# A change to a kernel

A Trainium2 kernel in Tile for eight cores. Each change is traced through the code before it is run; then its result is given, and at the end why.

## The inputs

From the reference program:

~~~python
kernel_name = 'mk_sandwich_d1_jaxref_r4_25b501'
~~~

The reference program's inputs, by name, type and shape, before any split over the cores:

~~~text
L0_attn_hidden_states: bfloat16 [16, 512, 256]
L0_attn_Wq: bfloat16 [256, 256]
L0_attn_bq: bfloat16 [256]
L0_attn_Wk: bfloat16 [256, 256]
L0_attn_bk: bfloat16 [256]
L0_attn_Wv: bfloat16 [256, 256]
L0_attn_bv: bfloat16 [256]
L0_ffn_ln_gamma: bfloat16 [256]
L0_ffn_ln_beta: bfloat16 [256]
L0_ffn_abel_w: bfloat16 [256, 256]
L0_ffn_abel_b: bfloat16 [256]
L0_ffn_moe_gate_w: bfloat16 [256, 8]
L0_ffn_moe_gate_b: bfloat16 [8]
L0_ffn_ew1: bfloat16 [8, 256, 512]
L0_ffn_eb1: bfloat16 [8, 512]
L0_ffn_ew2: bfloat16 [8, 512, 256]
L0_ffn_eb2: bfloat16 [8, 256]
L0_ffn_gens: bfloat16 [3, 256, 256]
L0_ffn_gc_w: bfloat16 [512, 1]
L0_ffn_gc_b: bfloat16 [1]
~~~

## The kernel

This version passes the check below. Parts that the changes do not touch are left out, as marked.

~~~python
import heapq
from contextlib import ExitStack
import concourse.bass as bass
import concourse.tile as tile
from concourse import mybir
BF = mybir.dt.bfloat16
F32 = mybir.dt.float32
F32R = mybir.dt.float32r
I32 = mybir.dt.int32
A = mybir.ActivationFunctionType
OP = mybir.AluOpType
PSUM = bass.MemoryType.PSUM
X = mybir.AxisListType.X
EPS = 1e-5
NSQ = 3
NT = 15
CORES = [list(range(8))]
# ... lines 18 to 35 left out
def kernel(tc, ins, outs):
    with ExitStack() as st:
        v = build(tc, ins, outs, st)
        with ExitStack() as fs:
            flag = ffn(v, fs, True)
        with tc.If(flag > 0):
            with ExitStack() as fs:
                ffn(v, fs, False)
def build(tc, ins, outs, st):
# ... lines 45 to 49 left out
    cp = st.enter_context(tc.tile_pool(name="const", bufs=1))
    wp = st.enter_context(tc.tile_pool(name="work", bufs=2))
# ... lines 52 to 77 left out
    gidx = nc.sync.snap(pid % 3, min_val=0, max_val=2)
    nc.sync.dma_start(out=gens[:], in_=W["ffn_gens"][bass.ds(gidx, 1)].rearrange("g (k p) d -> p (g k) d", p=128))
    load_x(1, nc.sync)
    load_x0(1, nc.sync)
    abw = cp.tile([128, 2, 264], BF, name="abw")
    nc.sync.dma_start(out=abw[:, :, 0:256], in_=W["ffn_abel_w"].rearrange("(k p) d -> p k d", p=128))
    nc.sync.dma_start(out=abw[:, :, 256:264], in_=W["ffn_moe_gate_w"].rearrange("(k p) d -> p k d", p=128))
    rowb = cp.tile([128, 264], BF, name="rowb")
    dve.memset(rowb[:], 0.0)
    nc.sync.dma_start(out=rowb[0:1, 0:256], in_=W["ffn_abel_b"].rearrange("(o d) -> o d", o=1))
    nc.sync.dma_start(out=rowb[0:1, 256:264], in_=W["ffn_moe_gate_b"].rearrange("(o d) -> o d", o=1))
    gcb = cp.tile([128, 256], BF, name="gcb")
    nc.sync.dma_start(out=gcb[:], in_=W["ffn_gc_w"].rearrange("d o -> o d")[:, 0:256].broadcast_to([128, 256]))
    gcbias = cp.tile([128, 1], BF, name="gcbias")
    nc.sync.dma_start(out=gcbias[:], in_=W["ffn_gc_b"].rearrange("(o d) -> o d", o=1).broadcast_to([128, 1]))
    eb2 = cp.tile([8, 256], BF, name="eb2")
    nc.sync.dma_start(out=eb2[:], in_=W["ffn_eb2"][:, :])
    w1 = cp.tile([128, 8, 2, 512], BF, name="w1")
    w2 = cp.tile([128, 8, 4, 256], BF, name="w2")
    for g in range(4):
        es = slice(2 * g, 2 * g + 2)
        nc.sync.dma_start(out=w1[:, es], in_=W["ffn_ew1"][es].rearrange("e (k p) h -> p e k h", p=128))
        nc.sync.dma_start(out=w2[:, es], in_=W["ffn_ew2"][es].rearrange("e (c p) d -> p e c d", p=128))
    zs = nc.dram_tensor("moe_zs", [NT * 128, 256], BF)
    ys = nc.dram_tensor("moe_ys", [NT * 128, 256], F32)
    ident = cp.tile([128, 128], BF, name="ident")
    pool.memset(ident[:], 0.0)
    pool.affine_select(out=ident[:], in_=ident[:], compare_op=OP.not_equal, fill=1.0, base=0,
                       pattern=[[-1, 128]], channel_multiplier=1)
    onesr = cp.tile([1, 128], BF, name="onesr")
    dve.memset(onesr[:], 1.0)
# ... lines 109 to 111 left out
    dve.memset(epst[:], EPS)
    nc.sync.dma_start(out=zs[:, :].rearrange("(s p) d -> p s d", p=128),
                      in_=dz[:, 0:256].unsqueeze(1).broadcast_to([128, NT, 256]))
    ps = st.enter_context(ExitStack())
    apl = ps.enter_context(tc.tile_pool(name="apl", bufs=1))
    scp = ps.enter_context(tc.tile_pool(name="scp", bufs=3, space=PSUM))
    ctp = ps.enter_context(tc.tile_pool(name="ctp", bufs=1, space=PSUM))
    gnp = ps.enter_context(tc.tile_pool(name="gnp", bufs=1, space=PSUM))
    gb = lambda n: gnp.tile([128, 512], F32, name=n, tag="genb")
    gbh = lambda n: gnp.tile([128, 1024], BF, name=n, tag="genb")
    sct = lambda n: scp.tile([128, 2, 512], F32, name=n, tag="sc")
    ctref = [ctp.tile([128, 512], F32, name="ct", tag="ct")]
    def warm(n, cols=512):
        p = sct("warm")
        for _ in range(n):
            pe.matmul(p[:, 0, 0:cols], lhsT=dz[:, 0:128], rhs=dz[:, 0:cols], start=True, stop=True)
    def warm_ct(n):
        for _ in range(n):
# ... lines 130 to 147 left out
    neghalf = cp.tile([128, 4], F32, name="neghalf")
    pool.memset(neghalf[:], -0.5)
# ... lines 150 to 163 left out
    def pool_setup2():
# ... lines 165 to 173 left out
        pool.affine_select(out=tri[:], in_=tri[:], compare_op=OP.is_gt, fill=0.0, base=0,
# ... lines 175 to 179 left out
    def prow(dst, var):
        tv = wp.tile([128, 4], F32, name="rs_e")
        pool.tensor_scalar(tv[:], var, EPS, None, op0=OP.add)
        pool.tensor_tensor(dst, tv[:], neghalf[:], op=OP.pow)
    def stats(src, n, name):
        bn = wp.tile([128, 4, 6], F32, name="bn")
        mv = wp.tile([128, 4, 2], F32, name="mv_" + name)
        for t in range(n):
            dve.bn_stats(bn[:, t, :], src(t))
        for t in range(n):
            dve.bn_aggr(mv[:, t, :], bn[:, t, :])
        return mv
# ... lines 192 to 195 left out
    vecT = cp.tile([128, 48], F32, name="vecT")
    vecb = cp.tile([128, 2], F32, name="vecb")
    gam = lambda k: vecT[:, k:k + 1]
    bet = lambda k: vecT[:, 2 + k:3 + k]
    eb1T = lambda e, c: vecT[:, 10 + e * 4 + c:11 + e * 4 + c]
    def xn_apply(b, t, mv, r, eng):
        eng.tensor_scalar(xn[b][:, t, :], xs[:, b, t, :], mv[:, t, 0:1], r[:, t:t + 1], op0=OP.subtract, op1=OP.mult)
    def q_evac(b, m, par, c0, n, p):
        dve.tensor_scalar(qT[b][:, par, m, c0:c0 + n], p, vecb[:, m:m + 1], qmask[:, par:par + 1], op0=OP.add, op1=OP.mult)
    def qk_mm(b, m, i, c0, n, p):
        for k in range(2):
            pe.matmul(p, lhsT=wT[:, i, k, m * 128:(m + 1) * 128], rhs=xnT[b][:, k, c0:c0 + n], start=(k == 0), stop=(k == 1))
# ... lines 208 to 237 left out
    for b in range(2):
        for m in range(2):
            for par in range(2):
                for i in range(6):
                    units.append(dict(b=b, m=m, par=par, pc=i // 2, js=(2 * (i % 2), 2 * (i % 2) + 1), first=i == 0, last=i == 5))
    for i, u in enumerate(units):
        u["pb"] = pbuf[i % NP]
    def scores(us):
        lists = []
        for u in us:
            u["sc"] = sct("sc")
            for s, j in enumerate(u["js"]):
                lists.append([(u, s, j) + q for q in PIECES[u["pc"]]])
        for i in range(4):
            for lst in lists:
                if i < len(lst):
                    u, s, j, kt, c0, c1, o = lst[i]
                    b, m, par = u["b"], u["m"], u["par"]
                    pe.matmul(u["sc"][:, s, o:o + c1 - c0], lhsT=kT[b][32 * j:32 * j + 32, m, kt * 128:(kt + 1) * 128],
                              rhs=qT[b][32 * j:32 * j + 32, par, m, c0:c1], start=True, stop=True)
    def expo(u):
        act.activation(u["pb"][:, 1:19, :].rearrange("p (s c) w -> p s (c w)", s=2)[:, :, 0:512],
                       u["sc"][:], A.Exp, scale=0.25)
    def pv(u):
# ... lines 262 to 266 left out
        for s, j in enumerate(u["js"]):
# ... lines 268 to 277 left out
    x2 = [cp.tile([128, 4, 256], F32, name=f"x2_{b}") for b in range(2)]
    zT = [cp.tile([128, 2, 512], BF, name=f"zT{b}") for b in range(2)]
    sc1 = [cp.tile([128, 4, 2], F32, name=f"sc1_{b}") for b in range(2)]
    WT = [cp.tile([8, 512], BF, name=f"WT{b}") for b in range(2)]
    Wd = [cp.tile([128, 4, 8], F32, name=f"Wd{b}") for b in range(2)]
    def mid(b, gb, gbh, routed):
        split = False
        mv = stats(lambda t: ctxn[b][:, t, :], 4, "ln2")
        r = wp.tile([128, 4], F32, name="r_ln2")
        prow(r[:], mv[:, :, 1])
        yield 3.4
        for t in range(4):
            if split and t > 1:
                pool.tensor_scalar(x2[b][:, t, :], ctxn[b][:, t, :], r[:, t:t + 1], None, op0=OP.mult)
                pool.tensor_tensor(x2[b][:, t, :], x2[b][:, t, :], xs[:, b, t, :], op=OP.add)
            else:
                dve.scalar_tensor_tensor(x2[b][:, t, :], ctxn[b][:, t, :], r[:, t:t + 1], xs[:, b, t, :],
                                         op0=OP.mult, op1=OP.add)
        dve.scalar_tensor_tensor(sc1[b][:, :, 1], mv[:, :, 0], -1.0, r[:], op0=OP.mult, op1=OP.mult)
        yield 2.8 if split else 1.5
        mv2 = stats(lambda t: x2[b][:, t, :], 4, "ln3")
        r2 = wp.tile([128, 4], F32, name="r2")
        v2 = wp.tile([128, 4], F32, name="v2")
        pool.tensor_scalar(v2[:], mv2[:, :, 1], 1.0 + EPS, EPS * EPS, op0=OP.mult, op1=OP.add)
        pool.tensor_tensor(r2[:], v2[:], neghalf[:], op=OP.pow)
        yield 2.5
        z = wp.tile([128, 4, 256], BF, name="z")
        for t in range(4):
            (pool if split and t > 1 else dve).tensor_scalar(z[:, t, :], x2[b][:, t, :], mv2[:, t, 0:1], r2[:, t:t + 1],
                                                             op0=OP.subtract, op1=OP.mult)
        prow(sc1[b][:, :, 0], mv2[:, :, 1])
        yield 2.8 if split else 1.6
        tp = gbh("ztp")
# ... lines 311 to 313 left out
        for k in range(2):
            dve.tensor_scalar(zT[b][:, k, :], tp[:, k * 512:k * 512 + 512], gam(k), bet(k), op0=OP.mult, op1=OP.add)
        yield 2.0
        lg = gb("lg")
        for t in range(4):
            o = lg[:, t * 8:t * 8 + 8]
            for k in range(2):
                pe.matmul(o, lhsT=zT[b][:, k, t * 128:(t + 1) * 128], rhs=abw[:, k, 256:264], start=(k == 0), stop=False)
            pe.matmul(o, lhsT=onesq[:], rhs=rowb[:, 256:264], start=False, stop=True)
# ... lines 323 to 331 left out
        dve.tensor_tensor(d[:], mx[:, :, 1], mx[:, :, 0], op=OP.subtract)
        dve.tensor_scalar(d[:], d[:], -80.0, None, op0=OP.max)
        dx = wp.tile([128, 4], F32, name="dx")
        pool.tensor_tensor(dx[:], ebase[:], d[:], op=OP.pow)
        ww = wp.tile([128, 4, 2], F32, name="ww")
        s = wp.tile([128, 4], F32, name="ds")
# ... lines 338 to 344 left out
        if routed:
            yield from route(z, oh, gb)
# ... lines 347 to 351 left out
        dve.tensor_tensor(Wd[b][:], ohw[:, :, 0, :], ohw[:, :, 1, :], op=OP.add)
        dve.tensor_copy(Wb[b][:], Wd[b][:])
        if routed:
            dve.tensor_copy(w0[:], ww[:])
    def w_transpose(b, gbh):
        wt_ps = gbh("wt_ps")
        for t in range(4):
            pe.transpose(wt_ps[0:8, t * 128:(t + 1) * 128], Wb[b][:, t, :], ident[:])
        dve.tensor_copy(WT[b][:], wt_ps[0:8, 0:512])
    Wb = [cp.tile([128, 4, 8], BF, name=f"Wb{b}") for b in range(2)]
    w0 = cp.tile([128, 4, 2], F32, name="w0")
    slot = cp.tile([128, 4, 2], I32, name="slot")
    ovexp = cp.tile([1, 8], I32, name="ovexp")
    zg = cp.tile([128, NT - 4, 256], BF, name="zg")
# ... lines 366 to 368 left out
    zgT = cp.tile([128, 2, (NT + 1) * 128], BF, name="zgT")
    def route(z, oh, gb):
# ... lines 371 to 381 left out
        r3 = rk[:, 0:32].rearrange("p (t e) -> p t e", e=8)
# ... lines 383 to 387 left out
        ov = wp.tile([128, 8], F32, name="ov")
        dve.tensor_reduce(ov[:], gt[:], axis=X, op=OP.add)
        dve.tensor_tensor(rb[:], r3, bc(base8), op=OP.add)
        end = wp.tile([128, 8], F32, name="end")
        dve.tensor_tensor_scan(end[:], ones8[:], ov[:], 0.0, op0=OP.mult, op1=OP.add)
        dl = wp.tile([128, 8], F32, name="dl")
        dve.tensor_tensor(dl[:], end[:], ov[:], op=OP.subtract)
        dve.scalar_tensor_tensor(dl[:], dl[:], 128.0, off8[:], op0=OP.mult, op1=OP.add)
        pos = wp.tile([128, 4, 8], F32, name="pos")
        dve.scalar_tensor_tensor(pos[:], r3, 128.0, bc(dl), op0=OP.is_ge, op1=OP.mult)
# ... lines 398 to 402 left out
        dve.tensor_copy(slot[:], sf[:])
        prev = []
        for k in range(2):
            for t in range(4):
                i = pool.indirect_dma_start(out=zs[:, :], out_offset=bass.IndirectOffsetOnAxis(ap=slot[:, t, k:k + 1], axis=0),
# ... lines 408 to 410 left out
                prev.append(i.ins.name)
        zv = zs[:, :].rearrange("(s p) d -> p s d", p=128)
        for g in range(1, 4):
            n = min(4, NT - 4 * g)
            nc.sync.dma_start(out=zg[:, 4 * g - 4:4 * g - 4 + n, :], in_=zv[:, 4 * g:4 * g + n, :])
        rr = wp.tile([128, 4, 4], F32, name="rr")
        dve.scalar_tensor_tensor(rr[:], M[:, :, 0:4], -1000.0, r3[:, :, 0:4], op0=OP.mult, op1=OP.add)
# ... lines 418 to 423 left out
        dve.tensor_scalar(ovexp[:], oe[:], 7.0, None, op0=OP.min)
# ... lines 425 to 430 left out
    def gathered0(gb, i, eng):
# ... lines 432 to 436 left out
        for k in range(2):
            dst = zgT[:, k, 256 * i:256 * i + 256]
            if eng[k] is dve:
                dve.tensor_scalar(dst, p[:, k * 256:k * 256 + 256], gam(k), bet(k), op0=OP.mult, op1=OP.add)
            else:
                act.activation(dst, p[:, k * 256:k * 256 + 256], A.Identity, scale=gam(k), bias=bet(k))
    def gathered(gbh):
        for g in range(1, 4):
            n = min(4, NT - 4 * g)
            tp = gbh("zgtp")
            for k in range(2):
                for s in range(n):
                    pe.transpose(tp[:, k * 512 + s * 128:k * 512 + (s + 1) * 128], zg[:, 4 * g - 4 + s, k * 128:(k + 1) * 128], ident[:])
            dve.tensor_scalar(zgT[:, 0, g * 512:g * 512 + n * 128], tp[:, 0:n * 128], gam(0), bet(0), op0=OP.mult, op1=OP.add)
            act.activation(zgT[:, 1, g * 512:g * 512 + n * 128], tp[:, 512:512 + n * 128], A.Identity, scale=gam(1), bias=bet(1))
# ... lines 452 to 457 left out
    epl = ps.enter_context(tc.tile_pool(name="epl", bufs=1))
# ... lines 459 to 473 left out
    def expm_local(NSQ, gb, gbh, et):
# ... lines 475 to 479 left out
        tp = gbh("gtp")
# ... lines 481 to 484 left out
        dve.tensor_copy(vecT[:], tp[:, 512:560])
# ... lines 486 to 511 left out
        dve.tensor_tensor(F[0][:], p, P1[:], op=OP.add)
        dve.scalar_tensor_tensor(P1T[:], A2T[:], Y2, BT[:], op0=OP.mult, op1=OP.add)
        yield
        p = prod(gb, E[:], DT[:])
        dve.tensor_tensor(FT[0][:], p, P1T[:], op=OP.add)
        yield
        for s in range(NSQ):
            a, n = s % 2, (s + 1) % 2
            if s < NSQ - 1:
                p = prod(gb, FT[a][:], F[a][:])
                dve.scalar_tensor_tensor(F[n][:], F[a][:], 2.0, p, op0=OP.mult, op1=OP.add)
                yield
            p = prod(gb, F[a][:], FT[a][:])
            dve.scalar_tensor_tensor(FT[n][:], FT[a][:], 2.0, p, op0=OP.mult, op1=OP.add)
            yield
        R = FT[NSQ % 2]
        for k in range(2):
            blk = R[:, k * 256 + k * 128:k * 256 + k * 128 + 128]
            dve.tensor_tensor(blk, blk, ident[:], op=OP.add)
        half = act.snap((act.partition_id() // 3) % 2, min_val=0, max_val=1)
        act.activation(mine[:, 0:256].unsqueeze(1), R[:].rearrange("p (k c) -> p k c", k=2)[:, bass.ds(half, 1), :], A.Copy)
        act.activation(mine[:, 256:260], chk[:], A.Copy)
        with tc.collective(replica_groups=CORES, shared_outs=[ex_all[:]], sems=1) as cc:
            (recv,) = cc.sems
            cc.remote_dma_broadcast_einops(ex_all[:], mine[:], remote_sem=recv, repeat="R p f -> S p R f")
            cc.wait_inc(recv, 16, acquire=[ex_all[:]])
    def expm_join(gb, et, fast):
        ET = lambda g: ex_all[:, g:g + 4:3, 0:256]
        E2, G = et("jE2"), et("jG")
        p = gb("ex_ps")
        for k in range(2):
            for o in range(2):
                pe.matmul(p[:, k * 256 + o * 128:k * 256 + o * 128 + 128], lhsT=ET(2)[:, o, k * 128:(k + 1) * 128],
                          rhs=identf[:], start=True, stop=True)
        dve.tensor_copy(E2[:], p[:])
        yield
        if fast:
            judge(gb)
            yield
        v = gcf
        for g in (2, 1, 0):
            p = gb("ex_ps")
            for m in range(2):
                for k in range(2):
                    pe.matmul(p[:, 2 * m:2 * m + 2], lhsT=ET(g)[:, k, m * 128:(m + 1) * 128], rhs=v[:, 2 * k:2 * k + 2],
                              start=(k == 0), stop=(k == 1))
            if g:
                v = wp.tile([128, 4], F32R, name=f"jv{g}")
                dve.tensor_copy(v[:], p[:, 0:4])
            else:
                pv_ = p[:, 0:4].rearrange("p (k a) -> p k a", a=2)[:, :, 0:1]
                dve.tensor_copy(Rx[:, :, 256:257], pv_)
                dve.tensor_tensor(Rx[:, :, 257:258], pv_, Rx[:, :, 256:257], op=OP.subtract)
            yield
            if g:
                p = prod(gb, ET(g - 1), E2[:] if g == 2 else G[:])
                if g == 2:
                    dve.tensor_copy(G[:], p)
                else:
                    dve.tensor_copy(Rx[:, :, 0:256], k_(p))
                yield
    gcf = cp.tile([128, 4], F32R, name="gcf")
    bad = cp.tile([2, 1], I32, name="bad")
    def judge(gb):
        p = gb("judge")
        pe.matmul(p[0:2, 0:32], lhsT=onesf[:], rhs=ex_all[:, :, 256:260], start=True, stop=True)
        c = p[0:2, 0:32].rearrange("p (r c) -> p r c", c=4)
        n = cp.tile([2, 8, 2], F32, name="judge_n")
        q = cp.tile([2, 8, 1], F32, name="judge_q")
        s = cp.tile([2, 2], F32, name="judge_s")
        dve.tensor_scalar(n[:], c[:, :, 0:2], 8191.5, None, op0=OP.is_ge)
        dve.tensor_reduce(s[:, 0:1], n[:].rearrange("p r c -> p (r c)"), axis=X, op=OP.add)
        dve.tensor_scalar(q[:], c[:, :, 2:3], 4.0, None, op0=OP.is_le)
        dve.tensor_reduce(s[:, 1:2], q[:].rearrange("p r c -> p (r c)"), axis=X, op=OP.add)
        dve.tensor_tensor(s[:, 0:1], s[:, 0:1], s[:, 1:2], op=OP.add)
        dve.tensor_scalar(bad[:], s[:, 0:1], -1.0, 24.0, op0=OP.mult, op1=OP.add)
    pool_setup(0)
    pool_setup2()
    pool_setup(1)
    man = ExitStack()
    man.enter_context(tc.manual_schedule(engines={mybir.EngineType.PE, mybir.EngineType.Activation, mybir.EngineType.DVE}))
    mv = stats(lambda t: xs[:, 0, (t + 1) % 4, :], 4, "ln1")
    rt = wp.tile([128, 4], F32, name="rs_t")
    r = wp.tile([128, 4], F32, name="r_ln1")
    act.activation(rt[:], mv[:, :, 1], A.Ln, bias=epst[:])
    act.activation(r[:], rt[:], A.Exp, scale=-0.5)
    def w_t(i):
        p = sct("wt")[:, 0, 0:256].bitcast(BF)
        w_transposes(i, p)
        act.activation(wT[:, i].rearrange("p k d -> p (k d)"), p, A.Copy)
# ... lines 602 to 606 left out
    for i, t in enumerate((1, 2, 3, 0)):
        dve.tensor_scalar(xn[0][:, t, :], xs[:, 0, t, :], mv[:, i, 0:1], r[:, i:i + 1], op0=OP.subtract, op1=OP.mult)
        for k in range(2):
            pe.transpose(tpv[:, k, t * 128:(t + 1) * 128], xn[0][:, t, k * 128:(k + 1) * 128], ident[:])
    vt = gbh("vt")
    pe.transpose(vt[:, 0:8], vec[0:8, :], ident[0:8, 0:8])
    dve.tensor_copy(xnT[0][:, 0, :], tpv[:, 0, :])
    act.activation(xnT[0][:, 1, :], tpv[:, 1, :], A.Copy)
# ... lines 615 to 618 left out
    act.activation(kT[0][:, 0, :], pq[:, 0, :], A.Copy)
    qk_mm(0, 0, 0, 0, 512, pq[:, 1, :])
    for par in range(2):
        q_evac(0, 0, par, 0, 512, pq[:, 1, :])
    wg = gb("warm")
    for _ in range(4):
        pe.matmul(wg[:], lhsT=dz[:, 0:128], rhs=dz[:], start=True, stop=True)
    scores(units[0:2])
    def bg_front1():
        mv = stats(lambda t: xs[:, 1, t, :], 4, "ln1")
        r = wp.tile([128, 4], F32, name="r_ln1")
        prow(r[:], mv[:, :, 1])
        yield 3.5
        for t in range(4):
            xn_apply(1, t, mv, r, dve)
        yield 3
        tp = gbh("tp")
        for k in range(2):
            for t in range(4):
                pe.transpose(tp[:, k * 512 + t * 128:k * 512 + (t + 1) * 128], xn[1][:, t, k * 128:(k + 1) * 128], ident[:])
# ... lines 639 to 645 stand in the diff
    def fill(until):
# ... lines 647 to 652 stand in the diff
                task(t + (d or gap), gap, gen)
        return n
    NS = len(units) // 2
    ex, mid0 = expm_local(NSQ, gb, gbh, et), mid(0, gb, gbh, True)
    fr, qk01, qk10, v1, qk11 = bg_front1(), bg_qk(0, 1), bg_qk(1, 0), bg_v(1), bg_qk(1, 1)
    v0 = bg_v(0)
    plan = {0: (v0, v0), 1: (ex, fr), 2: (qk01, None), 3: (qk01, fr), 4: (ex, None), 5: (fr, None), 6: (ex, None),
            7: (qk10, ex), 8: (qk10, None), 9: (v1, ex), 10: (v1, None), 11: (qk11, None), 12: (None, mid0),
            13: (qk11, mid0), 14: (ex, None), 15: (mid0, None), 16: (ex, mid0), 17: (None, mid0), 18: (None, mid0),
            19: (None, mid0), 20: (ex, mid0), 21: (ex, mid0), 22: (ex, mid0), 23: (ex, mid0), 24: (ex, None)}
    nwarm = {0: 0, 1: 3, 12: 5, 13: 3, 14: 6, 15: 6, 16: 3, 17: 2, 18: 5, 19: 5, 20: 2, 21: 2, 24: 0}
    for p in range(NS + 1):
        if p < NS:
            for u in units[2 * p:2 * p + 2]:
                expo(u)
        if p:
            pv(units[2 * p - 2])
            pv(units[2 * p - 1])
            if p in (13, NS):
                check_sums(p // NS)
        for i, g in enumerate(plan.get(p, (None, None))):
            if g is not None:
                next(g, None)
            if i:
                warm_ct(nwarm.get(p, 1))
            if i == 0 and p + 1 < NS:
                scores(units[2 * p + 2:2 * p + 4])
    for g in (fr, qk01, qk10, v0, v1, qk11):
        for _ in g:
            pass
    act.preload_act_table_set("gelu_and_others")
    man.close()
    ps.close()
    return locals()
def attend_guarded(v, b, gb, gbh):
    tc, nc, dve, act, pe, pool = (v[n] for n in ("tc", "nc", "dve", "act", "pe", "pool"))
    xs, wraw, vecT, bvb, ident, ctxn = (v[n] for n in ("xs", "wraw", "vecT", "bvb", "ident", "ctxn"))
    with tc.tile_pool(name="gp", bufs=2) as sp:
        mask = sp.tile([128, 4, 512], BF, name="mask", bufs=1)
        blocks = (7, 0, 1, 2, 3, 4, 5, 6)
        dve.memset(mask[:], 0.0)
        for i, q in enumerate(blocks):
            for j, k in enumerate(blocks):
                if not (q in (0, 7) or k in (0, 7) or abs(q - k) < 2):
                    dve.memset(mask[64 * (i % 2):64 * (i % 2) + 64, i // 2, 64 * j:64 * j + 64], -1e30)
        bq = sp.tile([128, 4], F32, name="bq", bufs=1)
        vq = sp.tile([4, 4, 32], BF, name="vq", bufs=1)
        dve.memset(vq[:], 0.0)
        nc.sync.dma_start(out=vq[:, :, 0:16], in_=v["W"]["attn_bq"].rearrange("(m j d) -> m j d", m=4, j=4))
        tp = gbh("g_tp")
        pe.transpose(tp[:, 0:4], vq[:].rearrange("m j d -> m (j d)"), ident[0:4, 0:4])
        dve.tensor_copy(bq[:], tp[:, 0:4])
        wqk = sp.tile([128, 2, 2, 16, 32], BF, name="wqk", bufs=1)
        wv = sp.tile([128, 2, 256], BF, name="wv", bufs=1)
        pool.memset(wqk[:], 0.0)
        for i in range(3):
            tp = gbh("g_tp")
# ... lines 710 to 716 left out
        mv = v["stats"](lambda t: xs[:, b, t, :], 4, "ln1")
        r = sp.tile([128, 4], F32, name="g_r")
        v["prow"](r[:], mv[:, :, 1])
        xn = sp.tile([128, 4, 256], BF, name="g_xn", bufs=1)
        xnT = sp.tile([128, 2, 512], BF, name="g_xnT", bufs=1)
        tp = gbh("g_tp")
        for t in range(4):
            dve.tensor_scalar(xn[:, t, :], xs[:, b, t, :], mv[:, t, 0:1], r[:, t:t + 1], op0=OP.subtract, op1=OP.mult)
# ... lines 725 to 727 left out
        va = sp.tile([128, 4, 256], BF, name="g_va", bufs=1)
# ... lines 729 to 733 left out
        for m in range(4):
# ... lines 735 to 744 left out
            for j in range(4):
                h = 4 * m + j
                for t in range(4):
# ... lines 748 to 750 left out
                    s = sp.tile([128, 512], F32, name="g_sc")
                    dve.scalar_tensor_tensor(s[:], p[:], 0.25, mask[:, t, :], op0=OP.mult, op1=OP.add)
                    mx = sp.tile([128, 3], F32, name="g_mx")
                    dve.tensor_reduce(mx[:, 0:1], s[:], axis=X, op=OP.max)
                    dve.tensor_scalar(mx[:, 1:2], mx[:, 0:1], -1.0, None, op0=OP.mult)
                    e = sp.tile([128, 512], BF, name="g_e")
                    act.activation(e[:], s[:], A.Exp, bias=mx[:, 1:2], accum_out=mx[:, 2:3])
                    dve.reciprocal(mx[:, 2:3], mx[:, 2:3])
                    tp = gbh("g_tp")
                    for k in range(4):
                        pe.transpose(tp[:, k * 128:(k + 1) * 128], e[:, k * 128:(k + 1) * 128], ident[:])
                    eT = sp.tile([128, 512], BF, name="g_eT")
                    dve.tensor_copy(eT[:], tp[:, 0:512])
                    p = gb("g_o")
                    for k in range(4):
                        pe.matmul(p[:, 0:16], lhsT=eT[:, k * 128:(k + 1) * 128], rhs=va[:, k, h * 16:h * 16 + 16],
                                  start=(k == 0), stop=(k == 3))
                    dve.tensor_scalar(ctxn[b][:, t, h * 16:h * 16 + 16], p[:, 0:16], mx[:, 2:3], None, op0=OP.mult)
# ... lines 769 to 775 stand in the diff
    hps = st.enter_context(tc.tile_pool(name="hps", bufs=4, space=PSUM, reuse_waits="tile"))
    yps = st.enter_context(tc.tile_pool(name="yps", bufs=2, space=PSUM, reuse_waits="tile"))
    gb = lambda n: gps.tile([128, 512], F32, name=n, tag="genb")
    gbh = lambda n: gps.tile([128, 1024], BF, name=n, tag="genb")
    if not fast:
        for b in range(2):
            attend_guarded(v, b, gb, gbh)
        with tc.tile_pool(name="gepl", bufs=1) as ep:
            for _ in v["expm_local"](12, gb, gbh, lambda n: ep.tile([128, 512], F32R, name=n)):
                pass
    hp = st.enter_context(tc.tile_pool(name="hp", bufs=2, reuse_waits="tile"))
    fp = st.enter_context(tc.tile_pool(name="fp", bufs=1, reuse_waits="tile"))
# ... lines 788 to 871 stand in the diff
                yg = hp.tile([128, 256], F32, name="yg", bufs=8)
# ... lines 873 to 886 stand in the diff
            pe.matmul(p[:, 0:256], lhsT=zT[b][:, k, t * 128:(t + 1) * 128], rhs=abw[:, k, 0:256], start=(k == 0), stop=False)
        pe.matmul(p[:, 0:256], lhsT=v["onesq"][:], rhs=rowb[:, 0:256], start=False, stop=True)
        act.activation(ab[b][:, t, :], p[:, 0:256], A.Gelu)
    def gate_abel(b, t):
# ... lines 891 to 896 stand in the diff
            pe.transpose(tp[:, k * 128:(k + 1) * 128], accb[b][:, t, k * 128:(k + 1) * 128], ident[:])
        mT = hp.tile([128, 256], BF, name="mT")
        act.activation(mT[:], tp[:, 0:256], A.Copy)
        yield
# ... lines 901 to 971 stand in the diff
                pass
# ... lines 973 to 1043 stand in the diff
~~~

## The check

Each version is built for the chip and then run in the instruction-level simulator with its race detector on. The run must end, and the outputs must be finite and agree with the reference within bounds. A version can fail by a data race, a semaphore race, a deadlock, NaN or inf, wrong values, a read of memory that it has not written, or a refusal by the build. The simulator fills memory that was never written with NaN and refuses most reads of bytes that still belong to an earlier tile. Tile gives a tile its slot at its first write; tiles of one tag take their slots in the order in which the code first writes them, while other ready work may be reordered; a deadlock over slots is found when the kernel is built.

## Change 1, to the kernel above

~~~diff
--- before.py
+++ after.py
@@ -639,7 +639,7 @@
         dve.tensor_copy(xnT[1][:].rearrange("p k t -> p (k t)"), tp[:])
     heap = []
     seq = [0]
-    done = [0]
+    now = [0]
     def task(t, gap, gen):
         heapq.heappush(heap, (t, seq[0], gap, gen))
         seq[0] += 1
@@ -647,6 +647,7 @@
         n = 0
         while heap and heap[0][0] < until:
             t, _, gap, gen = heapq.heappop(heap)
+            now[0] = t
             d = next(gen, "end")
             if d != "end":
                 n += 1
@@ -769,7 +770,7 @@
 def ffn(v, st, fast):
     tc, nc, cp = v["tc"], v["nc"], v["cp"]
     dve, act, pe, pool = v["dve"], v["act"], v["pe"], v["pool"]
-    zT, abw, rowb, onesr, gcb, gcbias = (v[n] for n in ("zT", "abw", "rowb", "onesr", "gcb", "gcbias"))
+    zT, abw, rowb, gcb, gcbias = (v[n] for n in ("zT", "abw", "rowb", "gcb", "gcbias"))
     w1, w2, eb2, WT, Wd, Rx, x2, sc1, ident, eb1T, out = (
         v[n] for n in ("w1", "w2", "eb2", "WT", "Wd", "Rx", "x2", "sc1", "ident", "eb1T", "out"))
     gps = st.enter_context(tc.tile_pool(name="gps", bufs=2, space=PSUM, reuse_waits="tile"))
@@ -788,84 +789,79 @@
     hgb = fp.tile([128, 1], F32, name="hgb")
     dve.tensor_scalar(hgb[:], gcbias[:], 0.5, None, op0=OP.mult)
     ab = [fp.tile([128, 4, 256], F32, name=f"ab{b}") for b in range(2)]
+    mixb = [fp.tile([128, 4, 256], F32, name=f"mixb{b}") for b in range(2)]
     gla = [fp.tile([128, 4], F32, name=f"gla{b}") for b in range(2)]
     acc = [fp.tile([128, 4, 256], F32, name=f"acc{b}") for b in range(2)]
     accb = [fp.tile([128, 4, 256], BF, name=f"accb{b}") for b in range(2)]
     fin = [fp.tile([128, 4, 256], BF, name=f"fin{b}") for b in range(2)]
-    def layer1(hf, e):
+    hpt = lambda n: v["zg"][:, 4 * (n == "jG"):4 * (n == "jG") + 4, :].rearrange("p a b -> p (a b)").bitcast(F32R)
+    ovexp, zgT, slot, ys, w0 = (v[n] for n in ("ovexp", "zgT", "slot", "ys", "w0"))
+    def new_h():
+        return hp.tile([128, 4, 256], BF, name="h", bufs=4)
+    def dense1(hf, e, d, h):
         b, c0 = hf // 2, 256 * (hf % 2)
-        h = hp.tile([128, 4, 256], BF, name="h", bufs=4)
-        for d in range(2):
-            p = hps.tile([128, 2, 256], F32, name="h_ps", tag="h")
-            for c in range(2):
-                for k in range(2):
-                    o = (2 * d + c) * 128
-                    pe.matmul(p[:, c, :], lhsT=w1[:, e, k, o:o + 128], rhs=zT[b][:, k, c0:c0 + 256],
-                              start=(k == 0), stop=(k == 1))
-            for c in range(2):
-                act.activation(h[:, 2 * d + c, :], p[:, c, :], A.Gelu, bias=eb1T(e, 2 * d + c))
-        return h
-    def layer2(hf, e, h):
+        p = hps.tile([128, 2, 256], F32, name="h_ps", tag="h")
+        for c in range(2):
+            for k in range(2):
+                o = (2 * d + c) * 128
+                pe.matmul(p[:, c, :], lhsT=w1[:, e, k, o:o + 128], rhs=zT[b][:, k, c0:c0 + 256],
+                          start=(k == 0), stop=(k == 1))
+        for c in range(2):
+            act.activation(h[:, 2 * d + c, :], p[:, c, :], A.Gelu, bias=eb1T(e, 2 * d + c))
+    def dense2(hf, e, u, h, ref):
         b = hf // 2
-        p = yps.tile([128, 2, 256], F32, name="y_ps", tag="y")
+        apart = hf == 3 and e == 7
+        if u == 0 or apart:
+            ref[:] = [yps.tile([128, 2, 256], F32, name="y_ps", tag="y")]
+        p = ref[0]
+        for c in range(4):
+            pe.matmul(p[:, u, :], lhsT=h[:, c, u * 128:(u + 1) * 128], rhs=w2[:, e, c, :], start=(c == 0), stop=(c == 3))
+        for w in ((u,) if apart else range(2) if u else ()):
+            t = 2 * (hf % 2) + w
+            dst = acc[b] if e < 7 else accb[b]
+            dve.scalar_tensor_tensor(dst[:, t, :], p[:, w, :], Wd[b][:, t, e:e + 1], acc[b][:, t, :], op0=OP.mult, op1=OP.add)
+    exps = None if not fast else list(range(8)) + list(nc.values_load_multi_w_load_instructions(
+        ovexp[0:1, 0:NT - 8], engines=[mybir.EngineType.PE, mybir.EngineType.Activation], min_val=0, max_val=7,
+        skip_runtime_bounds_check_because="clamped to 7 when written, a count is not negative")[1])
+    def sparse1(j, u, h):
+        e = exps[j]
+        p = hps.tile([128, 4, 128], F32, name="h_ps", tag="h")
+        for c in range(4):
+            for k in range(2):
+                w = w1[:, e, k, c * 128:(c + 1) * 128] if j < 8 else w1[:, bass.ds(e, 1), k, c * 128:(c + 1) * 128]
+                pe.matmul(p[:, c, :], lhsT=w, rhs=zgT[:, k, j * 128:(j + 1) * 128], start=(k == 0), stop=(k == 1))
+        for c in range(4):
+            bias = eb1T(e, c) if j < 8 else v["vecT"][:, bass.ds(e * 4 + (10 + c), 1)]
+            act.activation(h[:, c, u * 128:u * 128 + 128], p[:, c, :], A.Gelu, bias=bias)
+    def sparse2(i, u, h, ref):
+        j, n = 2 * i + u, min(2, NT - 2 * i)
+        if u == 0:
+            ref[:] = [yps.tile([128, 2, 256], F32, name="y_ps", tag="y")]
+        p = ref[0]
+        for c in range(4):
+            w = w2[:, j, c, :] if j < 8 else w2[:, bass.ds(exps[j], 1), c, :]
+            pe.matmul(p[:, u, :], lhsT=h[:, c, u * 128:u * 128 + 128], rhs=w, start=(c == 0), stop=(c == 3))
+        if u == n - 1:
+            y = hp.tile([128, 2, 256], F32, name="ysb", bufs=3)
+            dve.tensor_copy(y[:, 0:n, :], p[:, 0:n, :])
+            nc.sync.dma_start(out=ys[256 * i:256 * i + 128 * n, :].rearrange("(u p) d -> p u d", p=128), in_=y[:, 0:n, :])
+    def first_parts(hf, i, h):
+        if hf >= 0:
+            return [lambda d=d: dense1(hf, i, d, h) for d in range(2)]
+        return [lambda u=u: sparse1(2 * i + u, u, h) for u in range(min(2, NT - 2 * i))]
+    def second_parts(hf, i, h):
+        ref = []
+        if hf >= 0:
+            return [lambda u=u: dense2(hf, i, u, h, ref) for u in range(2)]
+        return [lambda u=u: sparse2(i, u, h, ref) for u in range(min(2, NT - 2 * i))]
+    def bias2(hf):
+        b, t0 = hf // 2, 2 * (hf % 2)
+        q = gb("eb2_ps")
         for u in range(2):
-            for c in range(4):
-                pe.matmul(p[:, u, :], lhsT=h[:, c, u * 128:(u + 1) * 128], rhs=w2[:, e, c, :],
-                          start=(c == 0), stop=(c == 3))
-        if e == 0:
-            q = gb("eb2_ps")
-            for u in range(2):
-                t = 2 * (hf % 2) + u
-                pe.matmul(q[:, u * 256:u * 256 + 256], lhsT=WT[b][:, t * 128:(t + 1) * 128], rhs=eb2[:], start=True, stop=True)
-            t = 2 * (hf % 2)
-            act.activation(acc[b][:, t:t + 2, :].rearrange("p t d -> p (t d)"), q[:], A.Copy)
-        for u in range(2):
-            t = 2 * (hf % 2) + u
-            dst = acc[b] if e < 7 else accb[b]
-            dve.scalar_tensor_tensor(dst[:, t, :], p[:, u, :], Wd[b][:, t, e:e + 1], acc[b][:, t, :],
-                                     op0=OP.mult, op1=OP.add)
-    PE_ACT = [mybir.EngineType.PE, mybir.EngineType.Activation]
-    ovexp, zgT, slot, ys, w0 = (v[n] for n in ("ovexp", "zgT", "slot", "ys", "w0"))
-    exps = None if not fast else list(range(8)) + list(nc.values_load_multi_w_load_instructions(
-        ovexp[0:1, 0:NT - 8], engines=PE_ACT, min_val=0, max_val=7,
-        skip_runtime_bounds_check_because="clamped to 7 when written, a count is not negative")[1])
-    def sparse1(i):
-        h = hp.tile([128, 4, 256], BF, name="h", bufs=4)
-        us = [u for u in range(2) if 2 * i + u < NT]
-        for u in us:
-            j = 2 * i + u
-            e = exps[j]
-            p = hps.tile([128, 4, 128], F32, name="h_ps", tag="h")
-            for c in range(4):
-                for k in range(2):
-                    w = w1[:, e, k, c * 128:(c + 1) * 128] if j < 8 else w1[:, bass.ds(e, 1), k, c * 128:(c + 1) * 128]
-                    pe.matmul(p[:, c, :], lhsT=w,
-                              rhs=zgT[:, k, j * 128:(j + 1) * 128], start=(k == 0), stop=(k == 1))
-            for c in range(4):
-                bias = eb1T(e, c) if j < 8 else v["vecT"][:, bass.ds(e * 4 + (10 + c), 1)]
-                act.activation(h[:, c, u * 128:u * 128 + 128], p[:, c, :], A.Gelu, bias=bias)
-        return h
-    def sparse2(i, h):
-        p = yps.tile([128, 2, 256], F32, name="y_ps", tag="y")
-        us = [u for u in range(2) if 2 * i + u < NT]
-        for u in us:
-            j = 2 * i + u
-            for c in range(4):
-                w = w2[:, j, c, :] if j < 8 else w2[:, bass.ds(exps[j], 1), c, :]
-                pe.matmul(p[:, u, :], lhsT=h[:, c, u * 128:u * 128 + 128], rhs=w, start=(c == 0), stop=(c == 3))
-        n = len(us)
-        y = hp.tile([128, 2, 256], F32, name="ysb", bufs=3)
-        dve.tensor_copy(y[:, 0:n, :], p[:, 0:n, :])
-        nc.sync.dma_start(out=ys[256 * i:256 * i + 128 * n, :].rearrange("(u p) d -> p u d", p=128), in_=y[:, 0:n, :])
+            t = t0 + u
+            pe.matmul(q[:, u * 256:u * 256 + 256], lhsT=WT[b][:, t * 128:(t + 1) * 128], rhs=eb2[:], start=True, stop=True)
+        act.activation(acc[b][:, t0:t0 + 2, :].rearrange("p t d -> p (t d)"), q[:], A.Copy)
     def combine():
-        v["w_transpose"](0, gbh)
-        for hf in range(2):
-            q = gb("eb2_ps")
-            for u in range(2):
-                t = 2 * hf + u
-                pe.matmul(q[:, u * 256:u * 256 + 256], lhsT=WT[0][:, t * 128:(t + 1) * 128], rhs=eb2[:], start=True, stop=True)
-            act.activation(acc[0][:, 2 * hf:2 * hf + 2, :].rearrange("p t d -> p (t d)"), q[:], A.Copy)
-            yield 1
         ygs = []
         for t in range(4):
             for k in range(2):
@@ -873,14 +869,21 @@
                 pool.indirect_dma_start(out=yg[:], out_offset=None, in_=ys[:, :],
                                         in_offset=bass.IndirectOffsetOnAxis(ap=slot[:, t, k:k + 1], axis=0))
                 ygs.append(yg)
-        yield 6.5
+        yield 1
+        v["w_transpose"](0, gbh)
+        yield 1.5
+        for hf in range(2):
+            bias2(hf)
+            yield 1.5
+        yield 5.5
         for hf in range(2):
             for t in (2 * hf, 2 * hf + 1):
                 for k in range(2):
                     dve.scalar_tensor_tensor((accb if k else acc)[0][:, t, :], ygs[2 * t + k][:], w0[:, t, k:k + 1],
                                              acc[0][:, t, :], op0=OP.mult, op1=OP.add)
-                    yield 0.3
-            yield from finals(hf)
+                yield 0.8
+            task(now[0] + 0.5, 0, finals(hf))
+            yield 3.5
     def abel(b, t):
         p = gb("ab_ps")
         for k in range(2):
@@ -891,6 +894,9 @@
         junk = hp.tile([128, 256], F32, name="junk")
         dve.scalar_tensor_tensor(junk[:], ab[b][:, t, :], 0.5, gcb[:], op0=OP.mult, op1=OP.mult, accum_out=gla[b][:, t:t + 1])
         dve.tensor_tensor(gla[b][:, t:t + 1], gla[b][:, t:t + 1], hgb[:], op=OP.add)
+        m = mixb[b][:, t, :]
+        pool.tensor_scalar(m, x2[b][:, t, :], sc1[b][:, t, 0:1], None, op0=OP.mult)
+        pool.tensor_tensor(m, m, ab[b][:, t, :], op=OP.add)
     def final(b, t):
         tp = gbh("mT_ps")
         for k in range(2):
@@ -901,71 +907,90 @@
         p = gb("r_ps")
         for k in range(2):
             pe.matmul(p[:, 0:258], lhsT=mT[:, k * 128:(k + 1) * 128], rhs=Rx[:, k, 0:258], start=(k == 0), stop=(k == 1))
+        yield
         th = hp.tile([128, 1], F32, name="th")
         gb_ = hp.tile([128, 1], F32, name="gbias")
         dve.scalar_tensor_tensor(gb_[:], p[:, 257:258], 0.5, gla[b][:, t:t + 1], op0=OP.mult, op1=OP.add)
         act.activation(th[:], p[:, 256:257], A.Tanh, bias=gb_[:], scale=0.5)
         d = hp.tile([128, 256], F32, name="dmix")
         dve.tensor_tensor(d[:], p[:, 0:256], ab[b][:, t, :], op=OP.subtract)
+        yield
         gate = hp.tile([128, 1], F32, name="gate")
         dve.tensor_scalar(gate[:], th[:], 0.5, 0.5, op0=OP.mult, op1=OP.add)
-        dve.scalar_tensor_tensor(d[:], d[:], gate[:], ab[b][:, t, :], op0=OP.mult, op1=OP.add)
-        yield
         o = hp.tile([128, 256], F32, name="omix")
-        dve.scalar_tensor_tensor(o[:], x2[b][:, t, :], sc1[b][:, t, 0:1], d[:], op0=OP.mult, op1=OP.add)
+        dve.scalar_tensor_tensor(o[:], d[:], gate[:], mixb[b][:, t, :], op0=OP.mult, op1=OP.add)
         bn = hp.tile([128, 6], F32, name="bnf")
         mv = hp.tile([128, 2], F32, name="mvf")
         dve.bn_stats(bn[:], o[:])
         dve.bn_aggr(mv[:], bn[:])
-        r3 = hp.tile([128, 1], F32, name="r3")
-        pool.tensor_scalar(r3[:], mv[:, 1:2], EPS, None, op0=OP.add)
-        pool.tensor_tensor(r3[:], r3[:], v["neghalf"][:, 0:1], op=OP.pow)
-        yield
-        c_ = hp.tile([128, 1], F32, name="cfin")
-        dve.scalar_tensor_tensor(c_[:], mv[:, 0:1], -1.0, r3[:], op0=OP.mult, op1=OP.mult)
-        dve.tensor_tensor(c_[:], c_[:], sc1[b][:, t, 1:2], op=OP.add)
+        r3 = hp.tile([128, 2], F32, name="r3")
+        pool.tensor_scalar(r3[:, 0:1], mv[:, 1:2], EPS, None, op0=OP.add)
+        pool.tensor_tensor(r3[:, 0:1], r3[:, 0:1], v["neghalf"][:, 0:1], op=OP.pow)
+        pool.tensor_tensor(r3[:, 1:2], mv[:, 0:1], r3[:, 0:1], op=OP.mult)
+        pool.tensor_tensor(r3[:, 1:2], sc1[b][:, t, 1:2], r3[:, 1:2], op=OP.subtract)
+        yield
         o2 = hp.tile([128, 256], F32, name="o2")
-        act.activation(o2[:], o[:], A.Identity, scale=r3[:], bias=c_[:])
+        act.activation(o2[:], o[:], A.Identity, scale=r3[:, 0:1], bias=r3[:, 1:2])
+        yield
         (dve if b and t > 1 else pool).tensor_tensor(fin[b][:, t, :], o2[:], x2[b][:, t, :], op=OP.add)
-    all_out = [fp.tile([128, 8, 512], BF, name=f"all_out{i}") for i in range(4)]
+    all_out = [fp.tile([128, 8, 512], BF, name=f"all_out{i}") for i in range(3)]
+    all_out += [fp.tile([128, 8, 256], BF, name=f"all_out{i}") for i in range(3, 5)]
     gather = []
     def open_gather():
-        gather.append(st.enter_context(tc.collective(replica_groups=CORES, shared_outs=[a[:] for a in all_out], sems=4)))
-        yield
-    def send(hf):
-        b, t0 = hf // 2, 2 * (hf % 2)
+        gather.append(st.enter_context(tc.collective(replica_groups=CORES, shared_outs=[a[:] for a in all_out], sems=5)))
+        yield
+    def send(i):
+        b, t0, n = ((0, 0, 2), (0, 2, 2), (1, 0, 2), (1, 2, 1), (1, 3, 1))[i]
         cc = gather[0]
-        every = all_out[hf]
-        cc.remote_dma_broadcast_einops(every[:], fin[b][:, t0:t0 + 2, :].rearrange("p t d -> p (t d)"), remote_sem=cc.sems[hf],
+        every = all_out[i]
+        cc.remote_dma_broadcast_einops(every[:], fin[b][:, t0:t0 + n, :].rearrange("p t d -> p (t d)"), remote_sem=cc.sems[i],
                                        repeat="R p f -> S p R f")
-        cc.wait_inc(cc.sems[hf], 16, acquire=[every[:]])
-        ev = every[:].rearrange("p r (t d) -> p r t d", t=2)
+        cc.wait_inc(cc.sems[i], 16, acquire=[every[:]])
+        ev = every[:].rearrange("p r (t d) -> p r t d", t=n)
         ov = out.rearrange("(r b) s d -> b s r d", b=2)[b]
-        for u in range(2):
+        for u in range(n):
             t = t0 + u
             if t == 0:
                 nc.sync.dma_start(out=ov[448:512], in_=ev[0:64, :, 0, :])
                 nc.sync.dma_start(out=ov[0:64], in_=ev[64:128, :, 0, :])
             else:
-                (nc.sync, nc.scalar)[u if hf == 3 else 0].dma_start(out=ov[64 + 128 * (t - 1):64 + 128 * t], in_=ev[:, :, u, :])
+                nc.sync.dma_start(out=ov[64 + 128 * (t - 1):64 + 128 * t], in_=ev[:, :, u, :])
+    GAPS = (0.9, 0.6, 0.6, 2.0, 0.8, 0)
     def finals(hf):
         b, t0 = hf // 2, 2 * (hf % 2)
         g = [final(b, t0), final(b, t0 + 1)]
-        for w in (0.4, 0.8, 0.8, 0.4):
+        for w in GAPS:
             for q in g:
                 next(q, None)
-                yield w
+            yield w
         send(hf)
+    def last_finals(u):
+        g = final(1, 2 + u)
+        for w in GAPS:
+            next(g, None)
+            yield w
+        send(3 + u)
     def mid1_():
         yield from v["mid"](1, gb, gbh, False)
+        yield 1
         v["w_transpose"](1, gbh)
+        yield 1.5
+        bias2(2)
+        yield 1.5
+        bias2(3)
     mid1 = mid1_()
     def abels(b):
         for t in range(4):
             abel(b, t)
+            yield 1
+            gate_abel(b, t)
+            yield 0.4
+    def gates(b):
+        for t in range(4):
+            gate_abel(b, t)
             yield
-            gate_abel(b, t)
-    hpt = lambda n: fp.tile([128, 512], F32R, name=n)
+    heap, task, fill, now = v["heap"], v["task"], v["fill"], v["now"]
+    heap.clear()
     if not fast:
         for b in range(2):
             for _ in v["mid"](b, gb, gbh, False):
@@ -973,71 +998,74 @@
             v["w_transpose"](b, gbh)
             for _ in abels(b):
                 pass
-        for _ in v["expm_join"](gb, hpt, False):
-            pass
-        for _ in open_gather():
-            pass
+        for g in (v["expm_join"](gb, hpt, False), open_gather()):
+            for _ in g:
+                pass
         for hf in range(4):
+            bias2(hf)
             for e in range(8):
-                layer2(hf, e, layer1(hf, e))
-            for _ in finals(hf):
-                pass
+                h = new_h()
+                for f in first_parts(hf, e, h) + second_parts(hf, e, h):
+                    f()
+            for u in range(2 if hf == 3 else 1):
+                for _ in last_finals(u) if hf == 3 else finals(hf):
+                    pass
         return
-    st.enter_context(tc.manual_schedule(engines={mybir.EngineType.Pool}))
-    hs = [(-1, i) for i in range(8)] + [(hf, e) for hf in range(2, 4) for e in range(8)]
-    heap, task, fill = v["heap"], v["task"], v["fill"]
-    heap.clear()
-    zgs, ex, mid0, left = v["gathered"](gbh), v["ex"], v["mid0"], []
+    st.enter_context(tc.manual_schedule(engines={mybir.EngineType.Pool, mybir.EngineType.PE, mybir.EngineType.Activation,
+                                                 mybir.EngineType.DVE}))
+    zgs, ex, mid0 = v["gathered"](gbh), v["ex"], v["mid0"]
     def exs():
         yield from ex
-        yield from v["expm_join"](gb, hpt, True)
-    def start():
-        v["gathered0"](gb, 0, (dve, dve))
-        v["gathered0"](gb, 1, (dve, act))
-        left.append(sparse1(0))
-        for _ in mid0:
-            pass
-        abel(0, 0)
-        abel(0, 1)
-        left.append(sparse1(1))
-        next(zgs)
-        sparse2(0, left[0])
-        abel(0, 2)
-        abel(0, 3)
-    with tc.manual_schedule(engines={mybir.EngineType.PE, mybir.EngineType.Activation, mybir.EngineType.DVE}):
-        start()
-    def gates():
-        for t in range(4):
-            gate_abel(0, t)
-            yield
-    task(-3, 1, mid1)
-    task(11, 1.2, exs())
-    task(16, 0.7, gates())
-    task(22, 0.7, abels(1))
-    task(21, 0.7, open_gather())
-    SF = 2.15
-    pend = [(-1, 1, left[1])]
+        g = v["expm_join"](gb, hpt, True)
+        yield JOIN
+        yield from g
+    v["gathered0"](gb, 0, (dve, dve))
+    v["gathered0"](gb, 1, (dve, act))
+    hs = [(-1, i) for i in range(8)] + [(hf, e) for hf in range(2, 4) for e in range(8)]
+    SF, JOIN = 2.2, 12
+    now[0] = 0
+    pend = []
+    task(0.1, 1, mid1)
+    task(0.2, 1, iter_pieces([lambda: [None for _ in mid0], lambda: abel(0, 0), lambda: abel(0, 1), lambda: next(zgs),
+                              lambda: abel(0, 2), lambda: abel(0, 3)]))
+    task(5.2, 2 * SF, zgs)
+    task(3.5, 1.5, exs())
+    task(14, 1, open_gather())
+    task(7, 1.2, gates(0))
+    task(20, 0.5, abels(1))
+    def run(t, parts):
+        for n, f in enumerate(parts):
+            f()
+            fill(t + SF * (n + 1) / len(parts))
+    flag = None
     for i, (hf, e) in enumerate(hs):
-        if i < 2:
-            continue
-        if i in (3, 5):
-            next(zgs)
-        h = layer1(hf, e) if hf >= 0 else sparse1(e)
+        h = new_h()
+        parts = first_parts(hf, e, h)
+        if len(pend) > 1:
+            q = pend.pop(0)
+            two = second_parts(*q)
+            parts = [x for pr in zip(parts, two) for x in pr] + parts[len(two):] + two[len(parts):]
+        else:
+            q = None
+        run(i * SF, parts)
         pend.append((hf, e, h))
-        if len(pend) > 2:
-            q = pend.pop(0)
-            if q[0] < 0:
-                sparse2(q[1], q[2])
-            else:
-                layer2(*q)
-            if q[1] == 7:
-                task(i * SF + 1.5, 1, combine() if q[0] < 0 else finals(q[0]))
-        fill(i * SF)
-        if i == 16:
+        if q and q[1] == 7:
+            task((i + 1) * SF + 1, 1, combine() if q[0] < 0 else finals(q[0]))
+        if i == 17:
             flag = nc.values_load(v["bad"][0:1, 0:1], min_val=0, max_val=24)
+    n = len(hs)
+    for q in pend:
+        if q[1] < 7:
+            run(n * SF, second_parts(*q))
+            n += 1
+    for u, f in enumerate(second_parts(*pend[-1])):
+        f()
+        task(n * SF + 0.5 + 0.6 * u, 1, last_finals(u))
+        fill(n * SF + 1)
+        n += 0.5
     fill(1e9)
-    for q in pend:
-        layer2(*q)
-    for _ in finals(3):
-        pass
     return flag
+def iter_pieces(fs):
+    for f in fs:
+        f()
+        yield 0.9
~~~

### Trace

1. The diff, in order.
 - `done` becomes `now`; `fill` sets `now[0] = t`.
 - `onesr` leaves the unpack list in `ffn`.
 - `mixb` is added (2 x 4 KiB per partition). `hpt` now views `zg` as F32R instead of allocating `jE2` and `jG`.
 - layer1/layer2 and the old `sparse1`/`sparse2` are split into `dense1`, `dense2`, `sparse1`, `sparse2` parts over tags "h" (4 banks) and "y" (2 banks). `bias2` writes `acc`.
 - `combine` is retimed and starts `finals` as separate tasks.
 - `gate_abel` adds two Pool operations into `mixb`.
 - `final` now has six steps, and `r3` is [128, 2].
 - `all_out` has five buffers with five semaphores; `send` has five cases; `GAPS` and `last_finals` are new.
 - The non-fast path is rewritten. The fast path puts Pool, PE, Activation and DVE in one manual schedule driven by the heap.

2. Names. `now`, `heap`, `task` and `fill` reach `ffn` through `return locals()`. `JOIN` is assigned before `exs` first runs. `iter_pieces` exists at module level when called. No printed line of `ffn` uses `onesr`. These close.

3. Does `hpt` overwrite `zg` before it is read? jE2 covers zg blocks 0..3 and jG covers 4..7 (1024 bf16 = 512 fp32 each). `gathered` reads blocks 0..3, 4..7 and 8..10. Its three steps fall at 0.2 + 3*0.9 = 2.9, at 5.2 and at 5.2 + 1.5 = 6.7. `exs` starts at 3.5 and then yields JOIN = 12, so E2 is written no earlier than 15.5. Every read is traced first, and Tile orders the later write behind them.

4. j = 4 starts at i = 2 (4.4), after 2.9; j = 8 at 8.8, after 5.2; j = 12 at 13.2, after 6.7. In order.

5. Arithmetic of `final`. The old o was x2*sc + ((p-ab)*gate + ab); the new one is d*gate + mixb with mixb = x2*sc + ab, which is equal. The old c_ was -mean*r + sc1; the new `r3[:, 1:2]` is sc1 - mean*r. All Pool operands lie in SBUF, so the rule that GpSimd cannot touch PSUM holds. `gates(0)` starts at 7, after the last `abel(0, 3)` at 4.7; `abels(1)` alternates abel and gate.

6. `dense2`: u = 0 opens the y tile, and u = 1 writes the other half of the same 2 KiB bank. The second `start` clears only written-bits, as the Trainium skill's page on PSUM states, and group 0 is already complete, so its data stay. DVE reads after both; for hf 3, e 7 each half has its own tile. `h` has bufs=4 and at most three are live.

7. Space. `all_out` is 3*8192 + 2*4096 = 32 KiB, as before. `mixb` adds 8 KiB, jE2 and jG give back 4 KiB. The total cannot be formed from the printed lines.

8. Times of the finals. `pend` pops item i-2. Sparse item 7 is popped at i = 9, so `combine` is at 10*2.2 + 1 = 23. Its yields give 24, 25.5, 27, 28.5, 34, 34.8, 35.6; there `finals(0)` is set for 36.1. Then 39.1, 39.9, 40.7; there `finals(1)` is set for 41.2. Item 15, (2, 7), is popped at i = 17, so `finals(2)` is at 18*2.2 + 1 = 40.6.

9. `finals(0)` by `GAPS`: steps at 36.1, 37.0, 37.6, 38.2, 40.2, 41.0. Its mT and r_ps tiles are finished by 37.6. Alone it meets no other user of "genb".

10. Question: do `finals(1)` and `finals(2)` collide over slots? The step times are:
 - `finals(2)` step 1: 40.6; step 2: 41.5; step 3: 42.1.
 - `finals(1)` step 1: 41.2; step 2: about 42.1.
 The heap pops 40.6, then 41.2, then 41.5. The fills at i = 18 end near 40.15, 40.7, 41.25 and 41.8, so dense parts may fall between them, but those use "h" and "y".

11. Slots at 40.6. For t = 0, 1 of b = 1, `tp = gbh("mT_ps")` takes a "genb" slot (gps has `bufs=2`), and `mT = hp.tile([128, 256], BF, name="mT")` takes an mT slot (hp has `bufs=2`). The copies `act.activation(mT[:], tp[:, 0:256], A.Copy)` free both genb slots. Both mT slots stay held until the step 2 matmuls with `lhsT=mT[...]`.

12. Slots at 41.2. `finals(1)` transposes t = 2 and t = 3 of b = 0, so two new mT_ps tiles fill both genb slots. Each is released by its copy into a new mT. Those copies need a third and a fourth mT, so the first waits for a `finals(2)` mT to be released.

13. Slots at 41.5. `p = gb("r_ps")` of `finals(2)` is first written by the matmul that reads the old mT. It needs a genb slot, and both hold `finals(1)` mT_ps tiles. The chain is: copy to the new mT waits for the old mT; the old mT waits for the r_ps matmul; that matmul waits for a genb slot; that slot waits for the copy. The cycle is closed.

14. Can scheduling avoid it? PE and Activation are in `manual_schedule`, so they follow the traced order. Tiles of one tag are also first written in code order, so r_ps cannot pass the two mT_ps tiles. The 0.3 margins (41.2 against 41.5) are far above float rounding. None of these times depends on a left-out line.

15. Remaining places. Near 42.1 the second step of `finals(1)` may precede step 3 of `finals(2)`, but the DVE and Activation readers that free r_ps depend on nothing of it, so that alone would only stall. `last_finals` starts at 55.5 and 57.2, and the first holds its r_ps only from 56.4 to 57.0, so nothing overlaps. The five sends have matching widths (n = 1 with 256 columns). The non-fast path runs each `finals` to its end, so it has no overlap.

16. Weighing: values, names and aliasing hold. The space growth cannot be settled here. The slot cycle between "mT" and "genb" is certain in the traced order and should be found when the kernel is built, so a deadlock is forecast.

Verdict before the run: it deadlocks (chance of passing: 6 in 100).

### Result

The version deadlocked.

~~~text
concourse.bass_interp.DeadlockException: Deadlock detected!
Tile zgtp_1758 (needed by I-1759, InstMatmult from kernel.py::449) is waiting for a slot of tag 'genb' of pool 'gps' (bufs=2); all of that tag's slots are held by ab_ps_1734, ab_ps_1739.
If the tiles on a line above must be live at the same time, raise bufs= for their tag or give some of them another tag.
Core 0, ins I-1608, BassTilePoolBoundary (release boundary of pool epl) from kernel.py::686 deadlocked waiting for instruction I-1786, InstActivation from kernel.py::532 to complete in instruction I-1608
Core 0, ins I-1608, BassTilePoolBoundary (release boundary of pool epl) from kernel.py::686 deadlocked waiting for instruction I-1782, InstTensorTensor from kernel.py::530 to complete in instruction I-1608
Core 0, ins I-1608, BassTilePoolBoundary (release boundary of pool epl) from kernel.py::686 deadlocked waiting for instruction I-1783, InstTensorTensor from kernel.py::530 to complete in instruction I-1608
Core 0, ins I-1608, BassTilePoolBoundary (release boundary of pool epl) from kernel.py::686 deadlocked waiting for instruction I-8037, BassTileRelease from test.py::541 to start in instruction I-1608
Core 0, ins I-1625, BassTilePoolBoundary (alloc boundary of pool fp) from kernel.py::788 deadlocked waiting for instruction I-1608, BassTilePoolBoundary (release boundary of pool epl) from kernel.py::686 to start in instruction I-1625
Core 0, ins I-1629, InstTensorScalarPtr from kernel.py::790 deadlocked waiting for instruction I-1625, BassTilePoolBoundary (alloc boundary of pool fp) from kernel.py::788 to complete in instruction I-1629
Core 0, ins I-1738, InstActivation from kernel.py::892 deadlocked waiting for instruction I-1625, BassTilePoolBoundary (alloc boundary of pool fp) from kernel.py::788 to complete in instruction I-1738
[cut]
~~~

## Trying a fix

`zgtp_1758` needs a slot of `genb` in `gps`, held by `ab_ps_1734` and `ab_ps_1739`. I-1738, the activation of `abel` into `ab`, waits for pool `fp` (I-1625), hence for `epl` (I-1608), hence for the tail of `expm_local`: I-1782, I-1783, I-1786. The new manual schedule holds Activation in traced order, with `abel(0, 0)` at 1.1 and `task(3.5, 1.5, exs())` behind it, so I-1786 cannot pass I-1738. The rest of the message is cut. The tail must be traced before the first write into `fp`; that task line sets this, and `JOIN` can keep the join near 15.5. Steps 10 to 13 also hold: `finals(2)` at 40.6 meets `finals(1)` at 41.2. It needs a start behind 42.7 for `genb`, and behind 43.2 so that its `omix` and `r3` follow the step at 45.3.

~~~diff
--- before.py
+++ after.py
@@ -1023,5 +1023,5 @@
     v["gathered0"](gb, 1, (dve, act))
     hs = [(-1, i) for i in range(8)] + [(hf, e) for hf in range(2, 4) for e in range(8)]
-    SF, JOIN = 2.2, 12
+    SF, JOIN = 2.2, 15.4
     now[0] = 0
     pend = []
@@ -1030,5 +1030,5 @@
                               lambda: abel(0, 2), lambda: abel(0, 3)]))
     task(5.2, 2 * SF, zgs)
-    task(3.5, 1.5, exs())
+    task(0.15, 1.5, exs())
     task(14, 1, open_gather())
     task(7, 1.2, gates(0))
@@ -1051,5 +1051,5 @@
         pend.append((hf, e, h))
         if q and q[1] == 7:
-            task((i + 1) * SF + 1, 1, combine() if q[0] < 0 else finals(q[0]))
+            task((i + 1) * SF + (1 if q[0] < 0 else 3.8), 1, combine() if q[0] < 0 else finals(q[0]))
         if i == 17:
             flag = nc.values_load(v["bad"][0:1, 0:1], min_val=0, max_val=24)
~~~

At 0.15 the tail of `expm_local` stands before every `abel`, so `epl` can be released and then `fp` allocated. The join begins at 15.55, behind the last read of `zg` at 6.7. `finals(2)` runs from 43.4 and reaches its fourth step at 45.5, behind 45.3. The risk is that `ex` likely has one step left, which rests on left-out lines, and that the first deadlock hid another slot cycle or a race. A pass is somewhat more likely than not. Chance of passing: 66 in 100.

The patched version passed the check.

The run confirms both changes together; neither was tried alone, and the patched version was not run on a chip. The patch cures the fault and gives up the start of `finals(2)` at 40.6. "must be traced before the first write into `fp`" is too wide: the write of `hgb` still stands earlier, outside the manual order. The forecast guessed from left-out lines that one step of `ex` was left.

## Why change 1 failed

A manually ordered instruction may not wait, even through the space of a closed pool, on one that stands behind it in that order. The rule follows from the message and the code. Before the change the same pools were opened in the same order, though `fp` held other tiles, and in `ffn` only `start()` was manual on PE, Activation and DVE. The tail of `expm_local` was traced outside it and could move ahead.

On a chip. The build stops while the instructions are being ordered, so no program exists and nothing reaches a chip.

The trace in hindsight. The outcome was right, but steps 11 to 14 decided on "mT" and "genb" at 41.5, while the build stopped on another wait for genb, traced at 2.9. Step 16 rests the forecast on "the slot cycle between "mT" and "genb"", which is not the one reported. Step 3 had 2.9 and 3.5 in hand but never asked what the tail of `ex` still held. Step 7 counted bytes without asking whose space `fp` takes. The times 40.6, 41.2 and 41.5 recount correctly, so the second cycle is likely real; no run shows it alone, and the patched version moves `finals(2)` away from it. The pass shows that the space sufficed, which step 7 left open.

To carry over. When a change puts engines under a manual order, check each manually ordered write into a pool that may take the space of a closed one: no remaining access to the closed pool may be held behind that write, directly or through another wait.
